# The GpSimd pause step placed among the indirect scatters and gathers: its instruction, its scratch tile, its synchronisation and how often it runs

A Trainium2 kernel in raw Bass, reviewed for correctness before it was run.

## The reference

~~~python
import numpy as np
import jax
import jax.numpy as jnp
def _softmax(x, axis=-1):
    return jax.nn.softmax(x, axis=axis)
def _gelu(x):
    return jax.nn.gelu(x, approximate=True)
def _silu(x):
    return jax.nn.silu(x)
def _sigmoid(x):
    return jax.nn.sigmoid(x)
def _layernorm(x, axis=-1, eps=1e-05):
    m = jnp.mean(x, axis=axis, keepdims=True)
    v = jnp.var(x, axis=axis, keepdims=True)
    return (x - m) / jnp.sqrt(v + eps)
def _scatter_add(tgt, idx, src, axis=0):
    return tgt.at[idx].add(src)
def _segment_sum(src, seg, n):
    return jax.ops.segment_sum(src, seg, n)
kernel_name = 'mk_xattn_ffn_d1_seqx_r4_91c804'
def setup_inputs(seed: int=0):
    np.random.seed(seed)
    _w = jnp.asarray
    def _rec_inputs():
        import jax
        import jax.numpy as jnp
        _rk = jax.random.key(seed)
        x = -0.0002928 + 1 * jax.random.normal(jax.random.fold_in(_rk, 1), (4, 1024, 256), jnp.float32)
        _lenS = 1024 - jax.random.randint(jax.random.fold_in(_rk, 7), (4,), 0, max(1, 1024 // 4) + 1, jnp.int32)
        _lenS2 = 77 - jax.random.randint(jax.random.fold_in(_rk, 8), (4,), 0, max(1, 77 // 4) + 1, jnp.int32)
        _ctx_1024P = jax.random.normal(jax.random.fold_in(_rk, 11), (4, 16, 256), jnp.float32)
        _ctx_1024c = jax.random.dirichlet(jax.random.fold_in(_rk, 511), 0.3 * jnp.ones((16,), jnp.float32), (4, 77))
        _ctx_1024t = jnp.einsum('bsk,bkd->bsd', _ctx_1024c, _ctx_1024P)
        _ctx_1024t = _ctx_1024t * jax.lax.rsqrt(jnp.mean(jnp.square(_ctx_1024t)) + 1e-12) * 0.953939
        ctx_1024 = -1.39393e-06 + 0.999914 * (_ctx_1024t + 0.3 * jax.random.normal(jax.random.fold_in(_rk, 611), (4, 77, 256), jnp.float32))
        _validS = jnp.arange(1024)[None, :] < _lenS[:, None]
        _validS2 = jnp.arange(77)[None, :] < _lenS2[:, None]
        _causal = jnp.tril(jnp.ones((1024, 1024), dtype=bool))
        mask_SxS2_ik0 = jnp.where(jnp.broadcast_to(_validS2[0:1, :], (1024, 77)), 0, 1).astype(jnp.int32)
        return (x, ctx_1024, mask_SxS2_ik0)
    x, ctx_1024, mask_SxS2_ik0 = _rec_inputs()
    def _L0_xattn_setup():
        import jax, jax.numpy as jnp
        import numpy as np
        D_MODEL = 256
        N_HEAD = 16
        B, S = (2, 512)
        key = jax.random.key(seed)
        ks = jax.random.split(key, 12)
        std = 1.0 / np.sqrt(D_MODEL)
        inp = {'q': jax.random.normal(ks[0], (B, S, D_MODEL), jnp.float32), 'k': jax.random.normal(ks[1], (B, S, D_MODEL), jnp.float32), 'v': jax.random.normal(ks[2], (B, S, D_MODEL), jnp.float32), 'mask': jnp.tril(jnp.ones((S, S), jnp.int32)), 'Wq': jax.random.normal(ks[3], (D_MODEL, D_MODEL), jnp.float32) * std, 'bq': jax.random.normal(ks[4], (D_MODEL,), jnp.float32) * std, 'Wk': jax.random.normal(ks[5], (D_MODEL, D_MODEL), jnp.float32) * std, 'bk': jax.random.normal(ks[6], (D_MODEL,), jnp.float32) * std, 'Wv': jax.random.normal(ks[7], (D_MODEL, D_MODEL), jnp.float32) * std, 'bv': jax.random.normal(ks[8], (D_MODEL,), jnp.float32) * std, 'Wo': jax.random.normal(ks[9], (D_MODEL, D_MODEL), jnp.float32) * std, 'bo': jax.random.normal(ks[10], (D_MODEL,), jnp.float32) * std}
        return inp
    _L0_xattn_all = _L0_xattn_setup()
    _L0_xattn_in = {k: v for k, v in _L0_xattn_all.items() if k in ('Wq', 'bq', 'Wk', 'bk', 'Wv', 'bv', 'Wo', 'bo')}
    del _L0_xattn_all
    def _L0_ffn_setup():
        import jax, jax.numpy as jnp
        import numpy as np
        H = 256
        I = 128
        E = 32
        TOP_K = 6
        N_GROUP = 8
        TOPK_GROUP = 4
        SCALE = 2.5
        N_SHARED = 2
        SI = I * N_SHARED
        B, S = (2, 256)
        key = jax.random.key(seed)
        ks = jax.random.split(key, 8)
        x = jax.random.normal(ks[0], (B, S, H), jnp.float32)
        gate_weight = jax.random.normal(ks[1], (E, H), jnp.float32) * 0.02
        e_score_correction_bias = jax.random.normal(ks[2], (E,), jnp.float32) * 0.01
        experts_gate_up = jax.random.normal(ks[3], (E, 2 * I, H), jnp.float32) * 0.02
        experts_down = jax.random.normal(ks[4], (E, H, I), jnp.float32) * 0.02
        shared_gate_w = jax.random.normal(ks[5], (SI, H), jnp.float32) * 0.02
        shared_up_w = jax.random.normal(ks[6], (SI, H), jnp.float32) * 0.02
        shared_down_w = jax.random.normal(ks[7], (H, SI), jnp.float32) * 0.02
        return {'x': x, 'gate_weight': gate_weight, 'e_score_correction_bias': e_score_correction_bias, 'experts_gate_up': experts_gate_up, 'experts_down': experts_down, 'shared_gate_w': shared_gate_w, 'shared_up_w': shared_up_w, 'shared_down_w': shared_down_w}
    _L0_ffn_all = _L0_ffn_setup()
    _L0_ffn_in = {k: v for k, v in _L0_ffn_all.items() if k in ('gate_weight', 'e_score_correction_bias', 'experts_gate_up', 'experts_down', 'shared_gate_w', 'shared_up_w', 'shared_down_w')}
    del _L0_ffn_all
    return {'x': x, 'ctx_1024': ctx_1024, 'mask_SxS2_ik0': mask_SxS2_ik0, 'L0_xattn_Wq': _L0_xattn_in['Wq'], 'L0_xattn_bq': _L0_xattn_in['bq'], 'L0_xattn_Wk': _L0_xattn_in['Wk'], 'L0_xattn_bk': _L0_xattn_in['bk'], 'L0_xattn_Wv': _L0_xattn_in['Wv'], 'L0_xattn_bv': _L0_xattn_in['bv'], 'L0_xattn_Wo': _L0_xattn_in['Wo'], 'L0_xattn_bo': _L0_xattn_in['bo'], 'L0_ffn_gate_weight': _L0_ffn_in['gate_weight'], 'L0_ffn_e_score_correction_bias': _L0_ffn_in['e_score_correction_bias'], 'L0_ffn_experts_gate_up': _L0_ffn_in['experts_gate_up'], 'L0_ffn_experts_down': _L0_ffn_in['experts_down'], 'L0_ffn_shared_gate_w': _L0_ffn_in['shared_gate_w'], 'L0_ffn_shared_up_w': _L0_ffn_in['shared_up_w'], 'L0_ffn_shared_down_w': _L0_ffn_in['shared_down_w']}
def reference(x, ctx_1024, mask_SxS2_ik0, L0_xattn_Wq, L0_xattn_bq, L0_xattn_Wk, L0_xattn_bk, L0_xattn_Wv, L0_xattn_bv, L0_xattn_Wo, L0_xattn_bo, L0_ffn_gate_weight, L0_ffn_e_score_correction_bias, L0_ffn_experts_gate_up, L0_ffn_experts_down, L0_ffn_shared_gate_w, L0_ffn_shared_up_w, L0_ffn_shared_down_w):
    import jax
    import jax.numpy as jnp
    def _L0_xattn_ref(q, k, v, mask, Wq, bq, Wk, bk, Wv, bv, Wo, bo):
        import jax, jax.numpy as jnp
        import numpy as np
        D_MODEL = 256
        N_HEAD = 16
        B, S = (2, 512)
        H = N_HEAD
        b, s, d = q.shape
        dh = d // H
        def split_heads(x, W, bias):
            y = x @ W.T + bias
            return y.reshape(b, -1, H, dh).transpose(2, 0, 1, 3)
        qh = split_heads(q, Wq, bq)
        kh = split_heads(k, Wk, bk)
        vh = split_heads(v, Wv, bv)
        scale = 1.0 / jnp.sqrt(jnp.float32(dh))
        scores = jnp.einsum('hbsd,hbtd->hbst', qh, kh) * scale
        scores = jnp.where(mask == 0, jnp.float32(-1000000000.0), scores)
        attn = jax.nn.softmax(scores, axis=-1)
        out = jnp.einsum('hbst,hbtd->hbsd', attn, vh)
        out = out.transpose(1, 2, 0, 3).reshape(b, s, d)
        return out @ Wo.T + bo
    def _L0_ffn_ref(x, gate_weight, e_score_correction_bias, experts_gate_up, experts_down, shared_gate_w, shared_up_w, shared_down_w):
        import jax, jax.numpy as jnp
        import numpy as np
        H = 256
        I = 128
        E = 32
        TOP_K = 6
        N_GROUP = 8
        TOPK_GROUP = 4
        SCALE = 2.5
        N_SHARED = 2
        SI = I * N_SHARED
        B, S = (2, 256)
        b, s, h = x.shape
        xf = x.reshape(-1, h)
        T = xf.shape[0]
        logits = xf.astype(jnp.float32) @ gate_weight.astype(jnp.float32).T
        scores = jax.nn.sigmoid(logits)
        sfc = scores + e_score_correction_bias[None, :]
        gs = E // N_GROUP
        group_scores = sfc.reshape(T, N_GROUP, gs).max(axis=-1)
        _, gidx = jax.lax.top_k(group_scores, TOPK_GROUP)
        gmask = jnp.zeros((T, N_GROUP), bool).at[jnp.arange(T)[:, None], gidx].set(True)
        smask = jnp.repeat(gmask, gs, axis=1)
        masked = jnp.where(smask, sfc, 0.0)
        _, topk_idx = jax.lax.top_k(masked, TOP_K)
        tw = jnp.take_along_axis(scores, topk_idx, axis=1)
        tw = tw / (tw.sum(-1, keepdims=True) + 1e-20)
        tw = (tw * SCALE).astype(xf.dtype)
        combine = jnp.zeros((T, E), xf.dtype).at[jnp.arange(T)[:, None], topk_idx].add(tw)
        def expert_step(acc, inp):
            gu, dn, c = inp
            g = xf @ gu[:I].T
            u = xf @ gu[I:].T
            o = jax.nn.silu(g) * u @ dn.T
            return (acc + c[:, None] * o, None)
        routed, _ = jax.lax.scan(expert_step, jnp.zeros_like(xf), (experts_gate_up, experts_down, combine.T))
        sh = jax.nn.silu(xf @ shared_gate_w.T) * (xf @ shared_up_w.T)
        shared_out = sh @ shared_down_w.T
        return (routed + shared_out).reshape(b, s, h)
    x = x + _L0_xattn_ref(_layernorm(x, axis=-1), ctx_1024, ctx_1024, mask_SxS2_ik0, L0_xattn_Wq, L0_xattn_bq, L0_xattn_Wk, L0_xattn_bk, L0_xattn_Wv, L0_xattn_bv, L0_xattn_Wo, L0_xattn_bo)
    x = x + _L0_ffn_ref(_layernorm(x, axis=-1), L0_ffn_gate_weight, L0_ffn_e_score_correction_bias, L0_ffn_experts_gate_up, L0_ffn_experts_down, L0_ffn_shared_gate_w, L0_ffn_shared_up_w, L0_ffn_shared_down_w)
    return x
_drawn_inputs = setup_inputs
def setup_inputs(seed=0):
    import zlib
    import numpy as np
    out = dict(_drawn_inputs(seed))
    spreads = {}
    factors = {'L0_xattn_bq': 3.331,
     'L0_xattn_bk': 8.0,
     'L0_ffn_gate_weight': 6.391,
     'L0_ffn_e_score_correction_bias': 8.0,
     'L0_ffn_experts_gate_up': 5.826,
     'L0_ffn_experts_down': 5.798,
     'L0_ffn_shared_gate_w': 4.235,
     'L0_ffn_shared_up_w': 4.153,
     'L0_ffn_shared_down_w': 4.165}
    for name, (base, spread) in spreads.items():
        noise = np.random.default_rng([zlib.crc32(name.encode()), seed]).standard_normal(out[name].shape)
        drawn = base * np.exp(spread * noise) if base else spread * noise
        out[name] = jnp.asarray(drawn.astype(out[name].dtype))
    for name, factor in factors.items():
        out[name] = (out[name] * factor).astype(out[name].dtype)
    return out
~~~

## The kernel before

This version passed the check below.

Parts that the change does not touch are left out, as marked.

~~~python
import concourse.bass as bass
from concourse import mybir
from contextlib import ExitStack
import itertools
import numpy as np
B, S, D = 4, 1024, 256
C, H, DH = 77, 16, 16
E, I, TOPK = 32, 128, 6
NG, GS, TOPG = 8, 4, 4
SI = 256
P = 128
KT = D // P
NT = B * S // P
SB = S // P
ROUTE_SCALE = 2.5
EPS = 1e-5
HC = H * C
NCH = -(-HC // P)
PV = DH + 1
HCOLS = 4 * C
MASKED = -float(2 ** 60)
REGION = B * S + P
SHARE = B * S // P
TAKEN, FIRST_TAKEN = -3.0e38, 3.0e38
ROWS = P + E * REGION
NTB = -(-((B * S * TOPK + E * (P - 1)) // P) // 16) * 16
RX = 12
RY = 8
YP = RY // 2
W_LOADS = 5 + KT + 3 + 3
RG = 10
ADD0 = 26
OUT0 = ADD0 + 3
NPR = NTB // 2
UA, UB = 4, 8
WORK = 13056
def chunk_head(c):
    return min(P * c // C, H - 3)
CONST = {}
def _const_layout():
    at = 0
    for name, n in (("ident", P), ("submask", 2), ("vmask", NCH * 3), ("iota", E), ("regcol", 2),
                    ("jtile", 2), ("third", 3), ("half_neg", E), ("tri", P), ("ones", P), ("rep", HCOLS),
                    ("shares", E), ("step", 2 * NT + 2)):
        CONST[name] = (at, at + n)
        at += n
    return at
NCONST = _const_layout()
def constants():
    c = np.zeros((P, NCONST), np.float32)
    def put(name, a):
        lo, hi = CONST[name]
        c[:, lo:hi] = a
    p = np.arange(P)[:, None]
    put("ident", np.eye(P))
    put("submask", (p % 32) // DH == np.arange(2)[None])
    vm = np.zeros((P, NCH, 3))
    for ch in range(NCH):
        row = ch * P + np.arange(P)
        for j in range(3):
            vm[:, ch, j] = (row // C == chunk_head(ch) + j) & (row < HC)
    put("vmask", vm.reshape(P, -1))
    put("iota", np.arange(E)[None])
    put("regcol", np.concatenate([P + REGION * p, E * (P + REGION * p) + p - (E - 1)], 1))
    put("jtile", p + P * np.arange(2)[None] + 1)
    put("third", p == np.arange(3)[None])
    put("half_neg", -0.5)
    put("tri", p < np.arange(P)[None])
    put("ones", 1.0)
    put("rep", p == np.arange(HCOLS)[None] % C)
    put("shares", np.where(p < (REGION - P * SHARE) // SHARE, 2 * SHARE, SHARE) * np.arange(E)[None]
        + np.where(p < P // (2 * SHARE), 2 * SHARE, 0))
    put("step", np.arange(2 * NT + 2)[None] > NT)
    ids = np.zeros((P, NT + 1), np.int32)
    t = np.arange(NT)[None]
    ids[:, :NT] = (t % B) * S + (t // B) * P + p
    ids[:, NT] = B * S + p[:, 0]
    return c, ids
def build(nc, x, mask, wq, wk, wv, wo, bqk, bvo, ctx_t, gate_w, gate_b, egu, edn, sgu, sdn, const_in, ids_in, out):
    fp32, bf16, i32, u32 = mybir.dt.float32, mybir.dt.bfloat16, mybir.dt.int32, mybir.dt.uint32
    ALU, ACT, AX = mybir.AluOpType, mybir.ActivationFunctionType, mybir.AxisListType
    rows = nc.dram_tensor("rows", (ROWS, D), fp32, kind="Internal").ap()
    yrows = nc.dram_tensor("yrows", (NTB * P, D), fp32, kind="Internal").ap()
    tabd = nc.dram_tensor("tabd", (4, E, NT), fp32, kind="Internal").ap()
    x1d = nc.dram_tensor("x1d", (B * S, D), fp32, kind="Internal").ap()
    with ExitStack() as ctx:
        def sb(name, shape, dt=fp32):
            return ctx.enter_context(nc.sbuf_tensor(name, shape, dt))
        S_ = {}
        def sem(name):
            S_[name] = ctx.enter_context(nc.semaphore(name))
            return S_[name]
        wgu = sb("wgu", [P, E * KT * 2 * I])
        wdn = sb("wdn", [P, E * D])
        wsgu = sb("wsgu", [P, KT, 2 * SI])
        wsdn = sb("wsdn", [P, KT, D])
        trib = sb("trib", [P, P], bf16)
        onesb = sb("onesb", [P, P], bf16)
        cst = sb("cst", [P, NCONST])
        bias_qk = sb("bias_qk", [P, 4])
        bo3 = sb("bo3", [3, D], bf16)
        gbias = sb("gbias", [P, E])
        store = sb("store", [P, NT * D])
        stats1 = sb("stats1", [P, NT, 6])
        mean1 = sb("mean1", [P, NT])
        shift1 = sb("shift1", [P, NT])
        rstd1 = sb("rstd1", [P, NT])
        tmp1 = sb("tmp1", [P, 2, NT])
        work = sb("work", [P, WORK])
        mx = sb("mx", [P, H])
        rsum = sb("rsum", [P, H])
        stats2 = sb("stats2", [P, 6])
        mv2 = sb("mv2", [P, 2, 2])
        var2 = sb("var2", [P, 2])
        rstd2 = sb("rstd2", [P, 2])
        gexp = sb("gexp", [P, 2, E])
        gsum = sb("gsum", [P, E])
        score = sb("score", [P, 2, E])
        sfc = sb("sfc", [P, E])
        gmax = sb("gmax", [P, NG + 8 - TOPG])
        gtop = sb("gtop", [P, 8])
        gleft = sb("gleft", [P, NG + 8 - TOPG])
        masked = sb("masked", [P, E + 8 - TOPK])
        etop = sb("etop", [P, 8])
        eleft = sb("eleft", [P, E + 8 - TOPK])
        sel = sb("sel", [P, NT, E], bf16)
        selcum = sb("selcum", [P, E], bf16)
        wsel = sb("wsel", [P, NT, E])
        wnorm = sb("wnorm", [P, 3, NT])
        place = sb("place", [P, E, NT])
        stepb = sb("stepb", [P, 2 * NT + 2], bf16)
        regionb = sb("regionb", [P, E], bf16)
        dest = sb("dest", [P, NT, 8], u32)
        padrow = sb("padrow", [P, D])
        hold = sb("hold", [P, 1])
        sched = sb("sched", [P, 2])
        table = sb("table", [1, 4 * P], i32)
        tails = sb("tails", [1, E], i32)
        att = []
        def carve(base, at, shape):
            n = int(np.prod(shape[1:]))
            v = base[:, at:at + n]
            names = "abcd"[:len(shape) - 1]
            if len(shape) > 2:
                v = v.rearrange("p (%s) -> p %s" % (" ".join(names), " ".join(names)),
                                **{k: d for k, d in zip(names[1:], shape[2:])})
            return v, at + n
        wk_sb, at = carve(wdn, 0, [P, KT, D])
        wv_sb, at = carve(wdn, at, [P, KT, D])
        ctxT, at = carve(wdn, at, [P, KT, B * C])
        vrows, at = carve(wdn, at, [P, B, D])
        bv_row, at = carve(wdn, at, [P, D])
        gb_row, at = carve(wdn, at, [P, E])
        bo_f, at = carve(wdn, at, [P, D])
        bo_r, at = carve(wdn, at, [P, D])
        bo_s, at = carve(wdn, at, [P, D])
        assert at <= E * D
        maskw = wgu[:, 0:S].bitcast(i32)
        bo_p = wgu[:, S:S + 3 * P]
        at = 0
        for shape in ([P, 2, D],) * 6 + ([P, 2, NCH * P], [P, NCH, P], [P, 4, D], [P, KT, D], [P, KT, D], [P, KT, E],
                      [P, 2, B, 2 * C], [P, B, NCH, 3, PV], [P, S // 2], [P, HCOLS // 2]):
            v_, at = carve(work, at, shape)
            att.append(v_)
        assert at <= WORK
        xn, xnT, qT, o, oT, x1, probs, pT, rowb, wq_sb, wo_sb, wg_sb, kbd, vbd, maskb, repb = att
        maskb, repb = maskb[0:C, :].bitcast(bf16), repb[0:C, :].bitcast(bf16)
        pTf = pT.rearrange("p a b -> p (a b)")
        xe, at = carve(work, 0, [P, RX, D])
        xeT, at = carve(work, at, [P, 2, 2 * D])
        act, at = carve(work, at, [P, 2, 2 * I])
        hid, at = carve(work, at, [P, 2, 2 * I])
        eqk, at = carve(work, at, [P, TOPK, E])
        wst0, at = carve(work, at, [P, 2, 2 * KT * I])
        slotw, at = carve(work, at, [P, 2, 8])
        outb, at = carve(work, at, [P, 3, D])
        wst1a, at = carve(work, at, [P, 2 * KT * I])
        assert at <= 12 * 256 + 2 * NCH * P + NCH * P + 4 * D
        yg, yg_end = carve(work, 12 * 256 + 3 * NCH * P + 4 * D, [P, RG, D])
        ye, at = carve(work, yg_end, [P, YP, 2 * D])
        wst1b, at = carve(work, at, [P, 2 * KT * I])
        assert at <= WORK
        wst = [[wst0[:, 0, :], wst0[:, 1, :]], [wst1a, wst1b]]
        shg, at = carve(work, 12 * 256 + 3 * NCH * P + 4 * D, [P, 2, B * P])
        shh, at = carve(work, at, [P, 4, B * P])
        x1b, at = carve(work, at, [P, 2, B * D])
        assert at <= WORK
        bc, at = carve(work, 0, [P, 4, E, NT])
        told, at = carve(work, at, [P, E, NT])
        begun, at = carve(work, at, [P, NT + 1])
        begun_i, at = carve(work, at, [P, NT + 1])
        fresh, at = carve(work, at, [P, NT])
        tab, at = carve(work, at, [P, 5 * NT])
        run, at = carve(work, at, [P, 2, 2 * NT])
        apart, at = carve(work, at, [P, NT])
        thr, at = carve(work, at, [P, NT])
        codes, at = carve(work, at, [P, 2 * P])
        codes = codes[0:1, :].bitcast(i32)
        assert at <= 12 * 256 + 3 * NCH * P
        bank = [ctx.enter_context(nc.psum_tensor(f"bank{i}", [P, 512], fp32)) for i in range(4, 8)]
        sc_ps = ctx.enter_context(nc.psum_tensor("sc_ps", [P, 4, 512], fp32))
        xT_ps = bank[1][:, 0:D].rearrange("p (k n) -> p k n", k=KT)
        q_ps = bank[1][:, 0:D]
        pT_ps = [bank[3], bank[2], bank[0]]
        pv_ps = bank[3][:, 0:H * PV]
        oT_ps = bank[0][:, 0:D]
        y_ps = bank[0][:, 0:D]
        x2T_ps = bank[2][:, 0:D].rearrange("p (k n) -> p k n", k=KT)
        lg_ps = bank[2][:, 0:E]
        rk_ps = bank[1][:, 0:E]
        VB = (0, 1, 2, 3, 7)
        ps8 = [sc_ps[:, i, :] for i in range(4)] + [b[:, :] for b in bank]
        vchunk = [ps8[VB[c // 2]][:, (c % 2) * B * 3 * DH:(c % 2 + 1) * B * 3 * DH] for c in range(NCH)]
        for name in ("ld_const ld_w ld_egu ld_edn ld_mask k_ps kbd_ready v_ps vrows vchunk_ps vbd_ready gb_ps gb_ready "
                     "top_ends bo_parts mask_ready repb_ready pad_ready probs_zero wg_free stats1_ready "
                     "pause mean1_ready norm1_ready tmp_ready var1_ready rstd1_ready "
                     "xn xT_ps xnT q_ps qT scores score_max0 score_max1 score_sub probs pT_ps0 pT_ps1 pT_ps2 pT0 pT1 pT2 pv o_rcp o "
                     "oT_ps oT y_ps x1 stats2 mv2 var2 rstd2 xn2 x2T_ps xn2T logits gate_exp "
                     "gate_add score sfc group expert sel wsel rank place dest selcum "
                     "counts tail_rows cum_ps fresh pos_ps sch tab tab_st tab_ld sched sch_ps table yaddr dest2 "
                     "sg_ps shg shh sy_ps base wnorm "
                     "xeT_ps xeT gu_ps act hid laid0 laid1 ye_ps ye slotw part").split():
            sem(name)
        ld_x = [sem(f"ld_x{i}") for i in range(SB)]
        x1_st = [sem(f"x1_st{i}") for i in range(2)]
        scat = [sem(f"scat{i}") for i in range(4)]
        tails_st = [sem(f"tails_st{i}") for i in range(3)]
        ld_x1 = [sem(f"ld_x1{i}") for i in range(2)]
        ld_xe = [sem(f"ld_xe{i}") for i in range(RX)]
        y_st = [sem(f"y_st{i}") for i in range(RY)]
        ld_y = [sem(f"ld_y{i}") for i in range(RG)]
        out_sts = [sem(f"out_st{i}") for i in range(3)]
        def need(eng, name, t, per=1):
            eng.wait_ge(S_[name], (t + 1) * per)
        def freed(eng, name, t, ring, per=1):
            if isinstance(t, int) and t < ring:
                return
            eng.wait_ge(S_[name], (t - (ring - 1)) * per)
        def stored(eng, sems, m, s):
            n = len(sems)
            per = 16 * TOPK if n == 4 else 16
            count = s * (UA // n) + m // n
            if not (isinstance(count, int) and count == 0):
                eng.wait_ge(sems[m % n], count * per)
        def read_out(eng, name, t, ahead):
            n = t + ahead + 1
            if not isinstance(n, int):
                eng.wait_ge(S_[name], n)
            elif n > 0:
                eng.wait_ge(S_[name], min(n, NT))
        def const(name):
            lo, hi = CONST[name]
            return cst[:, lo:hi]
        block = ctx.enter_context(nc.Block())
        TAILS = [0, 4, 16, E]
        def store_tails(eng, engine, part):
            need(eng, "tail_rows", 0)
            lo, hi = TAILS[part], TAILS[part + 1]
            _, starts = nc.values_load_multi_w_load_instructions(
                tails[0:1, lo:hi], engines=(engine,), min_val=0, max_val=ROWS - P,
                skip_runtime_bounds_check_because="a region's start and its count of rows stay in this range")
            for r in starts:
                eng.dma_start(rows[bass.ds(r, P), :], padrow[:, :]).then_inc(tails_st[part], 16)
        LEAD, LAG = 1, 6
# ... lines 265 to 290 left out
            for k in range(KT):
                sp.dma_start(ctxT[:, k, :].rearrange("p (b c) -> p b c", b=B),
                             ctx_t[:, k * P:(k + 1) * P, :].rearrange("b p c -> p b c")).then_inc(S_["ld_w"], 16)
            sp.dma_start(maskw[0:C, :], mask).then_inc(S_["ld_mask"], 16)
            for s in range(SB):
                sp.dma_start(store[:, s * B * D:(s + 1) * B * D].rearrange("p (b d) -> p b d", b=B),
                             x[:, s * P:(s + 1) * P, :].rearrange("b p d -> p b d")).then_inc(ld_x[s], 16)
            need(sp, "pad_ready", 0)
            sp.dma_start(rows[0:P, :], padrow[:, :]).then_inc(tails_st[0], 16)
            sp.dma_start(wsgu[:, :, :], sgu.rearrange("(k p) n -> p k n", p=P)).then_inc(S_["ld_egu"], 16)
            sp.dma_start(wsdn[:, :, :], sdn.rearrange("(k p) n -> p k n", p=P)).then_inc(S_["ld_egu"], 16)
            def ld_experts(t, m, s):
                if t == 0:
                    need(sp, "wg_free", 0)
                if t < E // 2:
                    e0 = 2 * t
                    sp.dma_start(wgu[:, e0 * 512:(e0 + 2) * 512].rearrange("p (e k n) -> p e k n", e=2, k=KT),
                                 egu[e0:e0 + 2].rearrange("e (k p) n -> p e k n", p=P)).then_inc(S_["ld_egu"], 16)
                elif t < E // 2 + E // 4:
                    if t == E // 2:
                        sp.wait_ge(S_["kbd_ready"], 2)
                        need(sp, "vbd_ready", 0, B + NCH)
                        need(sp, "gb_ready", 0)
                        sp.wait_ge(S_["bo_parts"], 9)
                    e0 = 4 * t - 2 * E
                    sp.dma_start(wdn[:, e0 * D:(e0 + 4) * D].rearrange("p (e n) -> p e n", e=4),
                                 edn[e0:e0 + 4].rearrange("e p n -> p e n")).then_inc(S_["ld_edn"], 16)
            def st_x1(t, m, s):
                need(sp, "x1", t)
                sp.dma_start(x1d[s * P + m * S:s * P + m * S + P, :], x1[:, m % 2, :]).then_inc(x1_st[m % 2], 16)
            def step(tile):
                at_tile(tile, 0, st_x1)
                at_tile(tile, 0, ld_experts)
            over_tiles(step)
            for one in x1_st:
                sp.wait_ge(one, 16 * NT // 2)
            def ld_x1s(s):
                if s >= 2:
                    need(sp, "base", s - 2, 2)
                sp.dma_start(x1b[:, s % 2, :].rearrange("p (b d) -> p b d", b=B),
                             x1d.rearrange("(b q) d -> q b d", b=B)[s * P:(s + 1) * P, :, :]).then_inc(ld_x1[s % 2], 16)
            ld_x1s(0)
            ld_x1s(1)
            store_tails(sp, mybir.EngineType.SP, 0)
            need(sp, "tab", 0)
            sp.dma_start(tabd.rearrange("q e t -> e q t"),
                         tab[0:E, NT:5 * NT].rearrange("e (q t) -> e q t", q=4)).then_inc(S_["tab_st"], 16)
            need(sp, "tab_st", 0, 16)
            sp.dma_start(bc[:, :, :, :].rearrange("p q e t -> p (q e t)"),
                         tabd.rearrange("(a q) e t -> a (q e t)", a=1).broadcast_to([P, 4 * E * NT])
                         ).then_inc(S_["tab_ld"], 16)
            store_tails(sp, mybir.EngineType.SP, 1)
            for s in range(2, SB):
                ld_x1s(s)
            sp.wait_ge(S_["table"], 2)
            need(sp, "yaddr", 0, 5)
            for q in range(3):
                sp.wait_ge(tails_st[q], 16 * (TAILS[q + 1] - TAILS[q] + (q == 0)))
            for one in scat:
                sp.wait_ge(one, 16 * TOPK * NT // 4)
            starts = {}
            def ld_tile(j):
                if j % UB == 0:
                    for i, r in enumerate(load_table(mybir.EngineType.SP, 2, j, UB, ROWS - P)):
                        starts[j + i] = r
                if j >= RX:
                    need(sp, "xeT_ps", (j - RX) // 2)
                sp.dma_start(xe[:, j % RX, :], rows[bass.ds(starts.pop(j), P), :]).then_inc(ld_xe[j % RX], 16)
            def st_rows(j):
                need(sp, "ye", j // 2)
                if j >= RY:
                    sp.wait_ge(y_st[j % RY], 16 * (j // RY))
                sp.dma_start(yrows[j * P:(j + 1) * P, :],
                             ye[:, (j // 2) % YP, (j % 2) * D:(j % 2 + 1) * D]).then_inc(y_st[j % RY], 16)
            def st_out(t):
                need(sp, "part", t, TOPK)
                b, s = t % B, t // B
                sp.dma_start(out[b, s * P:(s + 1) * P, :], outb[:, t % 3, :]).then_inc(out_sts[t % 3], 16)
            for j in range(RX):
                ld_tile(j)
            for n in range(OUT0 + NT * TOPK // 2):
                if n < NPR:
                    for j in (2 * n, 2 * n + 1):
                        st_rows(j)
                    for j in (2 * n + RX, 2 * n + RX + 1):
                        if j < NTB:
                            ld_tile(j)
                t, part = divmod(n - OUT0, TOPK // 2)
                if part == TOPK // 2 - 1 and t >= 0:
                    st_out(t)
            for i in range(3):
                sp.wait_ge(out_sts[i], 16 * len(range(i, NT, 3)))
        @block.gpsimd
        def _(pool):
            pool.memset(padrow[:, :], 0.0).then_inc(S_["pad_ready"], 1)
            pool.memset(probs[:, :, HC:NCH * P], 0.0).then_inc(S_["probs_zero"], 1)
            pool.memset(selcum[:, :], 0.0).then_inc(S_["selcum"], 1)
            pool.memset(gmax[:, NG:], FIRST_TAKEN).then_inc(S_["top_ends"], 1)
            pool.memset(masked[:, E:], FIRST_TAKEN).then_inc(S_["top_ends"], 1)
            need(pool, "ld_const", 0, 16)
            for half in range(2):
                mine = slice(half * NT // 2, (half + 1) * NT // 2)
                need(pool, "var1_ready", half)
                pool.tensor_tensor(rstd1[:, mine], tmp1[:, 0, mine], const("half_neg")[:, 0:NT // 2],
                                   ALU.pow).then_inc(S_["rstd1_ready"], 1)
            pauses = itertools.count(1)
            def pause():
                pool.tensor_tensor(hold[:, :], const("ones")[:, 0:1], const("half_neg")[:, 0:1],
                                   ALU.pow).then_inc(S_["pause"], 1)
                pool.wait_ge(S_["pause"], next(pauses))
            def scatter(half):
                def stage(t, m, s):
                    if half == 0:
                        need(pool, "dest", t)
                        need(pool, "xn2", t)
                    pause()
                    for k in range(half * TOPK // 2, (half + 1) * TOPK // 2):
                        pool.indirect_dma_start(rows[:, :], bass.IndirectOffsetOnAxis(ap=dest[:, t, k:k + 1], axis=0),
                                                rowb[:, m, :], None).then_inc(scat[m], 16)
                return stage
            def inverse_std(t, m, s):
                need(pool, "var2", t)
                freed(pool, "xn2", t, 2)
                pool.tensor_tensor(rstd2[:, m % 2:m % 2 + 1], var2[:, m % 2:m % 2 + 1], const("half_neg")[:, 0:1],
                                   ALU.pow).then_inc(S_["rstd2"], 1)
            def step(tile):
                at_tile(tile, 3, scatter(0))
                at_tile(tile, 3, scatter(1))
                at_tile(tile, 0, inverse_std)
            over_tiles(step)
            store_tails(pool, mybir.EngineType.Pool, 2)
            def gather(t):
                n = stored_before(t)
                need(pool, "dest2", t)
                for k in range(TOPK):
                    g = t * TOPK + k
                    if g == 0:
                        for j in range(n - RY, n):
                            pool.wait_ge(y_st[j % RY], 16 * (j // RY + 1))
                    elif n - 1 + k < NTB:
                        j = n - 1 + k
                        pool.wait_ge(y_st[j % RY], 16 * (j // RY + 1))
                    if g >= RG:
                        need(pool, "part", g - RG)
                    if g % 2 == 0:
                        pause()
                    pool.indirect_dma_start(yg[:, g % RG, :], None, yrows[0:n * P, :],
                                            bass.IndirectOffsetOnAxis(ap=dest[:, t, k:k + 1], axis=0)
                                            ).then_inc(ld_y[g % RG], 16)
            need(pool, "base", SB - 1, 2)
            for t in range(NT):
                gather(t)
        @block.scalar
        def _(a):
            for dst, src in ((wk_sb, wk), (wv_sb, wv), (wq_sb, wq), (wo_sb, wo), (wg_sb, gate_w)):
                a.dma_start(dst[:, :, :], src.rearrange("(k p) n -> p k n", p=P)).then_inc(S_["ld_w"], 16)
            for i in range(3):
                a.dma_start(bo_f[i:i + 1, :], bvo[1:2, :]).then_inc(S_["ld_w"], 16)
            a.dma_start(bias_qk[:, :], bqk).then_inc(S_["ld_w"], 16)
            a.dma_start(bv_row[0:1, :], bvo[0:1, :]).then_inc(S_["ld_w"], 16)
            a.dma_start(gb_row[0:1, :], gate_b.rearrange("(a n) -> a n", a=1)).then_inc(S_["ld_w"], 16)
            for b in range(B):
                need(a, "v_ps", b)
                a.activation(vrows[0:C, b, :], ps8[b][0:C, 0:D], ACT.Copy).then_inc(S_["vrows"], 1)
            def norm1(t, m, s):
                if t % (NT // 2) == 0:
                    need(a, "norm1_ready", t // (NT // 2))
                freed(a, "xT_ps", t, 2)
                a.activation(xn[:, m % 2, :], store[:, bass.ds(t * D, D)], ACT.Identity, bias=shift1[:, bass.ds(t, 1)],
                             scale=rstd1[:, bass.ds(t, 1)]).then_inc(S_["xn"], 1)
            def ev_xT(t, m, s):
                need(a, "xT_ps", t)
                freed(a, "q_ps", t, 2)
                a.activation(xnT[:, m % 2, :].rearrange("p (k n) -> p k n", k=KT), xT_ps, ACT.Copy).then_inc(S_["xnT"], 1)
            def ev_q(t, m, s):
                need(a, "q_ps", t)
                freed(a, "scores", t, 2)
                for h in range(2):
                    last = a.activation(qT[:, m % 2, h * P:(h + 1) * P], q_ps[:, h * P:(h + 1) * P], ACT.Identity,
                                        bias=bias_qk[:, h:h + 1])
                last.then_inc(S_["qT"], 1)
            def exps(t, m, s):
                need(a, "score_sub", t)
                a.activation(probs[:, m % 2, 0:HC], probs[:, m % 2, 0:HC], ACT.Exp,
                             scale=float(DH) ** -0.5).then_inc(S_["probs"], 1)
            def ev_pT(f):
                def stage(t, m, s):
                    need(a, f"pT_ps{f}", t)
                    if t >= 1:
                        a.wait_ge(S_["pv"], 3 * (t - 1) + f + 1)
                    n = min(4, NCH - 4 * f)
                    a.activation(pTf[:, 4 * f * P:(4 * f + n) * P], pT_ps[f][:, 0:n * P], ACT.Copy).then_inc(S_[f"pT{f}"], 1)
                return stage
            def ev_oT(t, m, s):
                need(a, "oT_ps", t)
                freed(a, "y_ps", t, 2)
                a.activation(oT[:, m % 2, :], oT_ps, ACT.Copy).then_inc(S_["oT"], 1)
            def ev_x2T(t, m, s):
                need(a, "x2T_ps", t)
                a.activation(store[:, t * D:(t + 1) * D].rearrange("p (k n) -> p k n", k=KT), x2T_ps,
                             ACT.Copy).then_inc(S_["xn2T"], 1)
            def gate_exp(t, m, s):
                need(a, "logits", t)
                freed(a, "gate_add", t, 2)
                a.activation(gexp[:, m % 2, :], lg_ps, ACT.Exp, scale=-1.0).then_inc(S_["gate_exp"], 1)
            def step(tile):
                at_tile(tile, 2, ev_pT(1))
                at_tile(tile, 1, exps)
                at_tile(tile, 0, ev_q)
                at_tile(tile, 4, ev_x2T)
                at_tile(tile, -1, norm1)
                at_tile(tile, 1, ev_pT(2))
                at_tile(tile, 4, gate_exp)
                at_tile(tile, -1, ev_xT)
                at_tile(tile, 2, ev_oT)
                at_tile(tile, 1, ev_pT(0))
            over_tiles(step)
            for s in range(SB):
                for h in range(2):
                    a.wait_ge(S_["sg_ps"], 2 * s + h + 1)
                    if s >= 1:
                        a.wait_ge(S_["shh"], 2 * (s - 1) + h + 1)
                    a.activation(shg[:, h, :], ps8[2 * h], ACT.Silu).then_inc(S_["shg"], 1)
            a.wait_ge(S_["table"], 2)
            def ev_xeT(i, m, q):
                need(a, "xeT_ps", i)
                freed(a, "gu_ps", i, 2)
                a.activation(xeT[:, m % 2, :], ps8[m % 2], ACT.Copy).then_inc(S_["xeT"], 1)
            def silu(i, m, q):
                need(a, "gu_ps", i)
                freed(a, "hid", i, 2)
                a.activation(act[:, m % 2, :].rearrange("p (w n) -> p w n", w=2),
                             ps8[2 + m % 2].rearrange("p (w n) -> p w n", w=2)[:, :, 0:I], ACT.Silu).then_inc(S_["act"], 1)
            named = {}
            def lay_weights(i, m, q):
                if m == 0:
                    for w, e in enumerate(load_table(mybir.EngineType.Activation, 0, 2 * i, 2 * UB, E - 1)):
                        if w % 2 == 1:
                            named[2 * i + w] = e
                freed(a, "gu_ps", i, 2)
                if i == 0:
                    need(a, "base", SB - 1, 2)
                a.activation(wst[1][m % 2], wgu[:, bass.ds(named.pop(2 * i + 1) * 512, 512)], ACT.Copy).then_inc(S_["laid1"], 1)
            def ev_ye(i, m, q):
                need(a, "ye_ps", i)
                if i == 0:
                    need(a, "base", SB - 1, 2)
                if i >= YP:
                    for w in range(2):
                        a.wait_ge(y_st[(2 * i + w) % RY], 16 * ((2 * i + w) // RY))
                a.activation(ye[:, i % YP, :], ps8[6 + m % 2], ACT.Copy).then_inc(S_["ye"], 1)
# ... lines 542 to 548 left out
        def _(pe):
            mm = nc.tensor.matmul
            ident = const("ident")
            pe.wait_ge(S_["ld_const"], 16)
            pe.wait_ge(S_["ld_w"], 16 * W_LOADS)
# ... lines 554 to 557 left out
            last.then_inc(S_["k_ps"], 1)
            ones_row = const("ones")[0:1, :]
            for b in range(B):
                for k in range(KT):
# ... lines 562 to 565 left out
            for c in range(NCH):
                off, n0 = c * P % C, chunk_head(c) * DH
                mm(vchunk[c].rearrange("p (b n) -> p b n", b=B), const("rep")[0:C, off:off + P],
                   vrows[0:C, :, n0:n0 + 3 * DH], start=True, stop=True).then_inc(S_["vchunk_ps"], 1)
            need(pe, "mask_ready", 0)
# ... lines 571 to 725 left out
            def number_blocks():
                need(pe, "fresh", 0)
                mm(ps8[7][0:E, 0:NT], const("tri")[0:E, 0:E], fresh[0:E, :], start=True, stop=False)
                mm(ps8[7][0:E, 0:NT], const("ones")[0:E, 0:E], begun[0:E, 0:NT], start=False,
                   stop=True).then_inc(S_["pos_ps"], 1)
            def lay_table():
# ... lines 732 to 787 left out
        def _(v):
# ... lines 789 to 818 left out
            v.wait_ge(S_["ld_const"], 16)
            v.tensor_copy(repb[:, :], const("rep")[0:C, :]).then_inc(S_["repb_ready"], 1)
            v.tensor_copy(trib[:, :], const("tri")).then_inc(S_["repb_ready"], 1)
            v.tensor_copy(onesb[:, :], const("ones")).then_inc(S_["repb_ready"], 1)
            v.tensor_copy(regionb[:, :], const("shares")).then_inc(S_["repb_ready"], 1)
            v.tensor_copy(stepb[:, :], const("step")).then_inc(S_["repb_ready"], 1)
            vm = const("vmask").rearrange("p (c j) -> p c j", c=NCH)
            for b in range(B):
                v.tensor_copy(vbd[:, b, :, :, DH], vm).then_inc(S_["vbd_ready"], 1)
# ... lines 828 to 832 left out
            f, r, acc3 = bo_f[0:3, :], bo_r[0:3, :], bo_s[0:3, :]
            third = const("third")
            steps = (lambda: v.tensor_copy(hi, f),
                     lambda: tt(r, f, hi, ALU.subtract),
# ... lines 837 to 850 left out
            for h in range(2):
                for sub in range(2):
                    last = ts(kbd[:, h, :, sub * C:(sub + 1) * C],
                              ps8[4 + h][:, 0:B * C].rearrange("p (b c) -> p b c", b=B),
                              bias_qk[:, 2 + h:3 + h], const("submask")[:, sub:sub + 1], ALU.add, ALU.mult)
                last.then_inc(S_["kbd_ready"], 1)
            for s in range(2, SB // 2):
# ... lines 858 to 916 left out
            def norm2(t, m, s):
                need(v, "rstd2", t)
                stored(v, scat, m, s)
                ts(rowb[:, m, 0:D], x1[:, m % 2, :], mv2[:, m % 2, 0:1], rstd2[:, m % 2:m % 2 + 1],
                   ALU.subtract, ALU.mult).then_inc(S_["xn2"], 1)
            iota = const("iota")
            def gate_add(t, m, s):
                need(v, "gate_exp", t)
# ... lines 925 to 1012 left out
            def begin_blocks():
# ... lines 1014 to 1020 left out
                tt(fresh[0:E, :], begun[0:E, 1:NT + 1], begun[0:E, 0:NT], ALU.subtract).then_inc(S_["fresh"], 1)
                ts(thr[0:E, :], begun[0:E, 0:NT], float(P), const("regcol")[0:E, 0:1], ALU.mult,
                   ALU.add).then_inc(S_["sch"], 1)
                ts(code, begun[0:E, 0:NT], float(P * E), const("regcol")[0:E, 1:2], ALU.mult,
                   ALU.add).then_inc(S_["sch"], 1)
            def follow_blocks():
# ... lines 1027 to 1041 left out
            def name_blocks(i):
                need(v, "tab_ld", 0, 16)
                if i == 1:
                    need(v, "sched", 0)
                v.scalar_tensor_tensor(told[:, :, :], bc[:, 0, :, :], const("jtile")[:, i:i + 1], bc[:, 1, :, :],
                                       ALU.is_equal, ALU.mult, accum_out=sched[:, i:i + 1]).then_inc(S_["sched"], 1)
            def read_table():
# ... lines 1049 to 1158 left out
def kernel(x, ctx_1024, mask_SxS2_ik0, L0_xattn_Wq, L0_xattn_bq, L0_xattn_Wk, L0_xattn_bk, L0_xattn_Wv, L0_xattn_bv,
           L0_xattn_Wo, L0_xattn_bo, L0_ffn_gate_weight, L0_ffn_e_score_correction_bias, L0_ffn_experts_gate_up,
           L0_ffn_experts_down, L0_ffn_shared_gate_w, L0_ffn_shared_up_w, L0_ffn_shared_down_w):
    import concourse.bacc as bacc
    from concourse.bass_utils import run_bass_kernel_spmd
    order = np.array([(4 * r + 2 * h + sub) * DH + d
                      for h in range(2) for r in range(4) for sub in range(2) for d in range(DH)])
    wq, wk = np.asarray(L0_xattn_Wq).T[:, order], np.asarray(L0_xattn_Wk).T[:, order]
    bq, bk = (np.asarray(b)[order].reshape(2, P).T for b in (L0_xattn_bq, L0_xattn_bk))
    const, ids = constants()
    arrays = {
        "x": x, "mask": np.asarray(mask_SxS2_ik0).T, "wq": wq, "wk": wk,
# ... lines 1171 to 1176 left out
        "sgu": np.concatenate([np.asarray(L0_ffn_shared_gate_w).T, np.asarray(L0_ffn_shared_up_w).T], 1),
        "sdn": np.asarray(L0_ffn_shared_down_w).T, "const": const, "ids": ids,
    }
    arrays = {f"in_{n}": np.ascontiguousarray(a) for n, a in arrays.items()}
    nc = bacc.Bacc("TRN2", target_bir_lowering=False, num_devices=1)
    aps = [nc.dram_tensor(n, a.shape, mybir.dt.from_np(a.dtype), kind="ExternalInput").ap() for n, a in arrays.items()]
    out = nc.dram_tensor("out", (B, S, D), mybir.dt.float32, kind="ExternalOutput").ap()
# ... lines 1184 to 1186 left out
~~~

## The change

The GpSimd queue interleaves a small filler instruction with its indirect DMAs, so that descriptor generation does not run as one unbroken burst. The change replaces the one-column `pow` and the queue's wait for its completion with a plain `memset` of a 128-column scratch tile. A pause now comes before every indirect DMA, instead of one for every three scatters or two gathers. The aim is an even spacing without stalling the GpSimd sequencer on a semaphore each time.

~~~diff
--- before.py
+++ after.py
@@ -1,8 +1,7 @@
 import concourse.bass as bass
 from concourse import mybir
 from contextlib import ExitStack
-import itertools
 import numpy as np
 B, S, D = 4, 1024, 256
 C, H, DH = 77, 16, 16
 E, I, TOPK = 32, 128, 6
@@ -131,9 +130,9 @@
         stepb = sb("stepb", [P, 2 * NT + 2], bf16)
         regionb = sb("regionb", [P, E], bf16)
         dest = sb("dest", [P, NT, 8], u32)
         padrow = sb("padrow", [P, D])
-        hold = sb("hold", [P, 1])
+        hold = sb("hold", [P, P])
         sched = sb("sched", [P, 2])
         table = sb("table", [1, 4 * P], i32)
         tails = sb("tails", [1, E], i32)
         att = []
@@ -392,20 +391,17 @@
                 mine = slice(half * NT // 2, (half + 1) * NT // 2)
                 need(pool, "var1_ready", half)
                 pool.tensor_tensor(rstd1[:, mine], tmp1[:, 0, mine], const("half_neg")[:, 0:NT // 2],
                                    ALU.pow).then_inc(S_["rstd1_ready"], 1)
-            pauses = itertools.count(1)
             def pause():
-                pool.tensor_tensor(hold[:, :], const("ones")[:, 0:1], const("half_neg")[:, 0:1],
-                                   ALU.pow).then_inc(S_["pause"], 1)
-                pool.wait_ge(S_["pause"], next(pauses))
+                pool.memset(hold[:, :], 0.0).then_inc(S_["pause"], 1)
             def scatter(half):
                 def stage(t, m, s):
                     if half == 0:
                         need(pool, "dest", t)
                         need(pool, "xn2", t)
-                    pause()
                     for k in range(half * TOPK // 2, (half + 1) * TOPK // 2):
+                        pause()
                         pool.indirect_dma_start(rows[:, :], bass.IndirectOffsetOnAxis(ap=dest[:, t, k:k + 1], axis=0),
                                                 rowb[:, m, :], None).then_inc(scat[m], 16)
                 return stage
             def inverse_std(t, m, s):
@@ -431,10 +427,9 @@
                         j = n - 1 + k
                         pool.wait_ge(y_st[j % RY], 16 * (j // RY + 1))
                     if g >= RG:
                         need(pool, "part", g - RG)
-                    if g % 2 == 0:
-                        pause()
+                    pause()
                     pool.indirect_dma_start(yg[:, g % RG, :], None, yrows[0:n * P, :],
                                             bass.IndirectOffsetOnAxis(ap=dest[:, t, k:k + 1], axis=0)
                                             ).then_inc(ld_y[g % RG], 16)
             need(pool, "base", SB - 1, 2)
~~~

## The check

The check is the build for the chip, then a run in the instruction-level simulator with its race detector on. The run must end, and the outputs must be finite and agree with the reference within bounds. The ways it can end:

A. it passes
B. a data race: two accesses to the same memory (SBUF, PSUM or DRAM) that nothing orders, a PSUM bank conflict among them
C. a semaphore race: a wait that different increments can meet, or an increment or clear that is not ordered with a wait and can change what the wait sees
D. deadlock or hang: instructions wait on each other for ever, whether the build finds the cycle, the simulator stops, or the run times out
E. NaN or inf turns up in an output or on the way
F. wrong values: finite, but they differ from the reference by more than the check allows
G. a read of memory that was never written or still holds another tile's data, or an access out of bounds
H. the build refuses the kernel: no space, an operand or instruction that the hardware rules do not allow, or a check of the builder such as low-precision accumulation
I. the chip stops the program with an error

## The review, before the run

**`hold`, the doubtful place.** Only `pause()` writes it, and nothing reads it. Before the change, each write was followed by `pool.wait_ge(S_["pause"], next(pauses))`, so write n had finished before write n+1 was issued.

Now the body is only `pool.memset(hold[:, :], 0.0).then_inc(S_["pause"], 1)`. The semaphore is still raised, but no engine shown waits on it.

The writes number 32 × 6 = 192 in `scatter` and 32 × 6 = 192 in `gather`. That makes 384 memsets over the same 128 × 512 bytes.

Other waits might order them by chance, so these were traced:
- Within one scatter half the queue is pause, DMA, pause, DMA, pause, DMA, with no wait between.
- `need(pool, "dest", t)` and `need(pool, "xn2", t)` stand before the first pause of half 0, not between the pauses of one half.
- The `scat[m]` and `ld_y` increments belong to DMAs that neither read nor write `hold`. Their completion says nothing about a memset that the GpSimd queue had not waited for.
- The `y_st` and `part` waits in `gather` have the same weakness.

The first pair of pauses in tile 0 is therefore two writes to the same bytes with only queue order between them.

On the chip this would be harmless: each Q7 core writes its own partitions in order, and every value is 0.0. The Trainium skill (GPSIMD Engine Reference) does say that completion gates only what waits on the instruction's semaphore and does not hold back the next Pool instruction. A detector that works from semaphore order has no edge here.

The kernel treats same-engine write-after-write as needing an edge elsewhere. In `name_blocks`, `if i == 1: need(v, "sched", 0)` makes VectorE wait for itself. The two instructions share only the output `told`, since their `sched` columns differ. Other visible rings, such as `xn`, `xeT`, `gexp` and `rstd2`, are rewritten only after a consumer's semaphore. No visible unguarded VectorE, ScalarE or GpSimd rewrite shows that the detector accepts one.

**Semaphore counts.** `pause` reaches 384 instead of 64 + 96 = 160. `scat` already reaches 16 × 6 × 8 = 768, so the range is no concern. No wait has become unreachable, because the only visible `pause` wait is gone. `scat`, `ld_y`, `y_st`, `dest2` and `part` keep their increments and thresholds. No deadlock or semaphore race follows.

**Scatter and gather data.** `dest[:, t, k:k + 1]` and `rowb[:, m, :]` are still guarded by `need(..., "dest", t)` and `need(..., "xn2", t)` before half 0, and half 1 follows on the same queue. Reuse of `rowb` is still guarded by `stored(v, scat, m, s)`. `yg` reuse is still guarded by `need(pool, "part", g - RG)`, and reads of `yrows` by the `y_st` waits. None of these relied on the old pause for ordering data.

**SBUF space.** `hold` grows from 4 to 512 bytes per partition. The visible tensors total about 212,600 bytes, or about 212,830 if each is padded to 32 bytes. The limit is about 208 KiB (224 KiB less 16 KiB). It fits by a few hundred bytes at most, which coarser padding or hidden constants could consume.

**Import.** `import itertools` is removed. Its only visible use was `itertools.count(1)`, which is removed too. A use in the omitted lines would stop the build, which is unlikely.

**Numerics and initialisation.** `memset` writes fp32 zeros into a dedicated tile and reads nothing. The old `pow` read constants that were already loaded. No output depends on `hold`, so values, NaN and bounds are unaffected.

The place that deserves the least trust is the unwaited `memset` in `pause()`. The open question is whether the detector counts GpSimd queue order as ordering two writes.

A 0.29, B 0.59, C 0.02, D 0.02, E 0.01, F 0.01, G 0.01, H 0.04, I 0.01

Forecast: B.

## The result

The version failed with a data race.

~~~text
RaceCondition: Single-core race (core 0)
WRITE(hold) without proper synchronization with prior op WRITE(hold) which is Pool instruction #16, but this WRITE is only synchronized with Pool instructions through #14.
Prior Instruction I-2866 :  PL Memset wait:S[xn2]>=1 out=[dt.float32@hold_set:[[128, 128], [1, 128]]] mode=Const constant=0  update:S[pause]++1
Current Instruction I-2870 :  PL Memset out=[dt.float32@hold_set:[[128, 128], [1, 128]]] mode=Const constant=0  update:S[pause]++1
~~~

## The repair

A later version passed the same check. Against the failing version:

~~~diff
--- before.py
+++ after.py
@@ -1,12 +1,13 @@
 import concourse.bass as bass
 from concourse import mybir
 from contextlib import ExitStack
+import itertools
 import numpy as np
 B, S, D = 4, 1024, 256
 C, H, DH = 77, 16, 16
 E, I, TOPK = 32, 128, 6
 NG, GS, TOPG = 8, 4, 4
 SI = 256
 P = 128
 KT = D // P
 NT = B * S // P
@@ -386,19 +387,23 @@
             pool.memset(selcum[:, :], 0.0).then_inc(S_["selcum"], 1)
             pool.memset(gmax[:, NG:], FIRST_TAKEN).then_inc(S_["top_ends"], 1)
             pool.memset(masked[:, E:], FIRST_TAKEN).then_inc(S_["top_ends"], 1)
             need(pool, "ld_const", 0, 16)
             for half in range(2):
                 mine = slice(half * NT // 2, (half + 1) * NT // 2)
                 need(pool, "var1_ready", half)
                 pool.tensor_tensor(rstd1[:, mine], tmp1[:, 0, mine], const("half_neg")[:, 0:NT // 2],
                                    ALU.pow).then_inc(S_["rstd1_ready"], 1)
+            pauses = itertools.count()
             def pause():
+                done = next(pauses)
+                if done:
+                    pool.wait_ge(S_["pause"], done)
                 pool.memset(hold[:, :], 0.0).then_inc(S_["pause"], 1)
             def scatter(half):
                 def stage(t, m, s):
                     if half == 0:
                         need(pool, "dest", t)
                         need(pool, "xn2", t)
                     for k in range(half * TOPK // 2, (half + 1) * TOPK // 2):
                         pause()
                         pool.indirect_dma_start(rows[:, :], bass.IndirectOffsetOnAxis(ap=dest[:, t, k:k + 1], axis=0),
~~~

## Which parts matter

Each of these was run through the same check:

- only the part of the repair at lines 4 to 4 (from `import numpy as np`) of the failing version: failed with a data race, as before

## Why

**The cause.** The failing version reduces `pause()` to `pool.memset(hold[:, :], 0.0).then_inc(S_["pause"], 1)`. Every call writes the same 128 × 128 tile. The earlier body ended with `pool.wait_ge(S_["pause"], next(pauses))`, which held the GpSimd queue until the write just issued had finished. That was the only wait on `pause` in the lines shown, and the change removed it. The semaphore is still raised, but no shown line waits on it.

The change also moved `pause()` inside the loop over `k` in `scatter`. The pair of writes that conflicts first therefore sits in one half of one tile.

**The order of events.** For `t` = 0 and half 0, the queue runs as follows:

1. `need(pool, "dest", t)` and `need(pool, "xn2", t)`. The second waits for `xn2` to reach 0 + 1 = 1.
2. For `k` = 0, the memset of `hold`, then an indirect DMA.
3. For `k` = 1, the memset of `hold` again, then an indirect DMA.

The message fits this. The prior instruction is a memset that carries `wait:S[xn2]>=1`, so it is the first pause of tile 0. The current instruction is a memset of the same bytes with no wait printed on it, and the first such write to follow is the one for `k` = 1. The DMA between them neither reads nor writes `hold`.

The detector says the later write is "only synchronized with Pool instructions through #14", while the earlier write is #16. Being later in the same queue did not count as ordering. With nothing waited on between the two, the synchronised point could not move up to #16. Which earlier wait set it at #14 cannot be counted from the lines printed.

**The repair.** These lines in `pause()` remove the fault:

- `pauses = itertools.count()` together with `done = next(pauses)` gives each call the number of pauses already issued: 0, 1, 2 and so on.
- `if done:` together with `pool.wait_ge(S_["pause"], done)` makes every call but the first wait for that many completions.

In the lines shown, only the memset raises `pause`, by one each time. A value of `done` therefore means that all earlier writes have finished. There are 32 × 6 = 192 calls in `scatter` and 192 in `gather`, so 384 writes and 383 waits, the last for 383. Each wait can be met, because its increments come from instructions earlier in the same queue.

This is a real ordering edge on the rewritten buffer and not merely a way to quiet the check. It is also placed differently from the original. The original waited straight after its write, before the next DMA was issued. The repair waits just before the next write, so an indirect DMA is not held by a wait on the pause in front of it.

`import itertools` has no effect on the race by itself. The run of that line alone failed with a data race as before. It only supplies the name that the new lines use. The hunk in `pause()` was not run without the import.

The larger `hold` and the exchange of `pow` for `memset` are not the fault: the repair keeps both, and the later version passed. The pauses also stay in front of every indirect DMA.

**Not settled.** The run stopped at one pair, so it does not show which of the other pairs would be reported. Some of them have waits between them that may or may not order them. Nothing here measures whether the pauses space the DMAs as intended.

## On a chip

Only the checker objects, as far as the code and one skill page go: every write stores 0.0 into `hold`, nothing shown reads it, and the GPSIMD Engine Reference gives each Q7 core its own 16 partitions, so two whole-tile memsets meet only within one core. No chip run is shown. With differing values or a reader of `hold`, this argument would not carry over.

## The review in hindsight

The review was right, in both the letter and the place. The deciding step was to stop treating queue order as ordering: "The first pair of pauses in tile 0 is therefore two writes to the same bytes with only queue order between them." The tool named exactly that kind of pair.

It reached this by asking whether any other wait could stand in for the removed one, and by seeing that there is no wait between the pauses of one scatter half. It then looked for the kernel's own habit and found `if i == 1: need(v, "sched", 0)`, where VectorE waits for itself before it rewrites `told`. That was good evidence, readable before any run, that a same-engine rewrite on VectorE, ScalarE or GpSimd needs an edge under this detector.

It also kept apart harm on the chip and objection by the checker. The 0.29 it left on A reflected the one thing that the code could not prove, namely how the detector treats GpSimd queue order.

## What to carry to other kernels

When a wait is dropped or an instruction is made to run more often, list the buffers it writes and find the edge between each write and the next one, scratch tiles that nobody reads included. In the run above, two GpSimd memsets of one tile with no wait between them were a race although one queue issued both in order. An increment that nothing waits on orders nothing. If stalling is the worry, and nothing reads the buffer or relies on the wait for other data, move the wait to just before the next write of the buffer, as the version that passed does, and do not delete it.
